# A change to a kernel

A Trainium2 kernel in raw Bass. Each change is traced through the code before it is run; then its result is given, and at the end why.

## The inputs

From the reference program:

~~~python
kernel_name = 'mk_conv_preact_d2_conv_nhwc128_r4_c935c3'
~~~

The reference program's inputs, by name, type and shape:

~~~text
x: float32 [16, 32, 32, 32]
L0_conv_ln_w: float32 [32]
L0_conv_ln_b: float32 [32]
L0_conv_Wq: float32 [32, 128]
L0_conv_Wk: float32 [32, 128]
L0_conv_Wv: float32 [32, 128]
L0_conv_Wg: float32 [32, 128]
L0_conv_bg: float32 [128]
L0_conv_Wo: float32 [128, 32]
L0_conv_bo: float32 [32]
L1_conv_alpha_in: float32 [1]
L1_conv_beta_in: float32 [1]
L1_conv_W_la: float32 [32, 32]
L1_conv_b_la: float32 [32]
L1_conv_W_ga: float32 [32, 32]
L1_conv_b_ga: float32 [32]
L1_conv_W_lb: float32 [32, 32]
L1_conv_b_lb: float32 [32]
L1_conv_W_gb: float32 [32, 32]
L1_conv_b_gb: float32 [32]
L1_conv_alpha_o: float32 [1]
L1_conv_beta_o: float32 [1]
L1_conv_W_go: float32 [32, 32]
L1_conv_b_go: float32 [32]
L1_conv_W_lo: float32 [32, 32]
L1_conv_b_lo: float32 [32]
~~~

## The kernel

This version passes the check below. Parts that the changes do not touch are left out, as marked.

~~~python
import concourse.bass as bass
from concourse import mybir
from contextlib import ExitStack
f32 = mybir.dt.float32
f16 = mybir.dt.float16
bf16 = mybir.dt.bfloat16
ACT = mybir.ActivationFunctionType
ALU = mybir.AluOpType
AX = mybir.AxisListType
N, L, D, H, C = 16, 32, 32, 8, 16
A2, A4 = 4, 8
SB = 4
NS = L // SB
QS = SB * A4
COLS = QS * N
HP = H // 2
EPS = 1e-5
HI, LO = 0, 1
def build(nc, x, ln_w, ln_b, Wq, Wk, Wv, Wg, bg, Wo, bo, al_in, be_in, W_la, b_la, W_ga, b_ga,
          W_lb, b_lb, W_gb, b_gb, al_o, be_o, W_go, b_go, W_lo, b_lo, out):
    ctx = ExitStack()
    with ctx:
        def sb(name, shape, dt=f32):
            return ctx.enter_context(nc.sbuf_tensor(name, shape, dt))
        sem_names = {}
        def sem(name):
            s = ctx.enter_context(nc.semaphore(name))
            sem_names[name] = s
            return s
# ... lines 30 to 37 left out
        Z = sb("Z", [128, 2, A4, 2, A2, D, SB], f16)
        t_sb = sb("t_sb", [128, 2, QS, H, N], f16)
        S_sb = sb("S_sb", [128, QS, A2, N])
        PP = sb("PP", [128, 2, QS, 128], f16)
        P2 = PP[:, 0].rearrange("p q (k m) -> p q k m", k=2)
        PT = PP[:, 1]
# ... lines 44 to 46 left out
        sums = sb("sums", [128, QS * A2])
# ... lines 48 to 79 left out
        ln_inv = sb("ln_inv", [128, A2 * SB])
        ln_mu = sb("ln_mu", [128, 2, A2 * SB])
        ln_var = sb("ln_var", [128, 2, A2 * SB])
        ln_ve = sb("ln_ve", [128, 2, A2 * SB])
        ln_rs = sb("ln_rs", [128, 2, A2 * SB])
        st1 = sb("st1", [128, 2, NS, N])
        w1_in = sb("w1_in", [128, A2, D])
        w2_in = sb("w2_in", [64, A2, D])
        w12_f = sb("w12_f", [128, 192])
        W1_bd = sb("W1_bd", [128, 2, 2, 2, D, A2], f16)
        Wgo_bd = sb("Wgo_bd", [128, 2, A2, D], f16)
        Wlo_bd = sb("Wlo_bd", [128, A2, D])
        b1_in = sb("b1_in", [128, 2, 2, D])
        b1_r = sb("b1_r", [128, 2, 2, 2, D])
        b1_s = sb("b1_s", [128, 3, 2, 2, D], bf16)
        B1 = sb("B1", [128, 2, 2, D, A2], bf16)
        ones_bf = sb("ones_bf", [128, 128], bf16)
        ones_col = sb("ones_col", [128, 1])
        col = sb("col", [128, 17])
# ... lines 99 to 101 left out
        (Bgo, Blo, Ain, Bin, Aout, Bout, V, RV, KR, KS, KT, CV, T0, BGH, RW, BOH, BLH) = range(17)
        gn_sq = th[:, :, :, :].rearrange("p k h c -> p (k h c)").rearrange("p (e m) -> p e m", e=A2)
        gn_x = [S_sb[:, 16 * k:16 * k + 16].rearrange("p q a n -> p (q a n)") for k in (0, 1)]
        z1 = [t_sb[:, k].rearrange("p q h i -> p (q h i)").rearrange("p (a n b) -> p a n b", a=A4, n=N)
              for k in (HI, LO)]
        z1f = [v.rearrange("p (f n b) -> p f n b", f=A4, n=4)
               for v in (zc[:, :, :, :, :].rearrange("p k a b d -> p (k a b d)"), sq[:, :])]
        a_buf = [u_sb[:, 2 * k:2 * k + 2].rearrange("p h q i -> p (h q i)")
                 .rearrange("p (c i) -> p c i", c=D) for k in (0, 1)]
        b_buf = [u_sb[:, 4 + 2 * k:6 + 2 * k].rearrange("p h q i -> p (h q i)")
                 .rearrange("p (c i) -> p c i", c=D) for k in (0, 1)]
        x_perm = u_sb[:, :, :, :].rearrange("p h q i -> p (h q i)").rearrange("p (b e d) -> p b e d", b=L, e=A2)
        bbd = [PP[:, :, :, :].rearrange("p k q m -> p (k q m)").bitcast(f32)
               .rearrange("p (n c j) -> p n c j", n=4, j=L), x_tok[:, :, :, :].rearrange("p a b c -> p (a b c)").rearrange("p (n c j) -> p n c j", n=4, j=L)]
        gt = [S_sb[:, 4 * k:4 * k + 4].rearrange("p q a n -> p (q a n)")
              .rearrange("p (m c a) -> p m (c a)", a=A2, m=2) for k in range(3)]
        x1_nfb = xT[:, :].rearrange("p (b f n) -> p b n f", f=A4, n=N)
        k_sb = og[:, :, :].rearrange("p h c -> p (h c)")
        kT = th[:, :, :, :].rearrange("p k h c -> p (k h c)")
        tg = Z[:, :, :, :, :, :, :].rearrange("p r f k e d b -> p (r f k e d b)").bitcast(f32)
        x2 = tg[:, 4096:8192]
        tg = tg[:, 0:4096]
        pair_n = lambda v, u: v[:, :, 2 * u:2 * u + 2]
        unit4 = lambda v, u: pair_n(v.rearrange("p (b n f) -> p b n f", n=N, f=A4), u)
        unit = lambda v, u: unit4(v, u).rearrange("p b n f -> p b (n f)")
# ... lines 127 to 131 left out
        zn_dram = nc.dram_tensor("zn_dram", [N, A4, NS, 2, A2, D * SB], f16, kind="Internal").ap()
        k_dram = nc.dram_tensor("k_dram", [D, A4, A2, N * L], f32, kind="Internal").ap()
        PS = [ctx.enter_context(nc.psum_tensor(f"PS{i}", [128, 512], f32)) for i in range(8)]
# ... lines 135 to 193 left out
        x1_sq = sem("x1_sq")
        x1_st = sem("x1_st")
        g2_ok = sem("g2_ok")
        g2_mm = sem("g2_mm")
        bbd_z = sem("bbd_z")
        z1_m = [sem("z1_m0"), sem("z1_m1")]
        z1_h = sem("z1_h")
        z1_l = [sem("z1_l0"), sem("z1_l1")]
        pj_mm = sem("pj_mm")
        pj_th = sem("pj_th")
        pj_ok = sem("pj_ok")
        bbd_ld = [sem("bbd_ld0"), sem("bbd_ld1")]
        k_mm = sem("k_mm")
        k_cp = sem("k_cp")
        k_sq = sem("k_sq")
        k_st = [sem("k_st0"), sem("k_st1")]
        kT_ld = [sem(f"kT_ld{g}") for g in range(4)]
        go_mm = sem("go_mm")
        go_th = sem("go_th")
# ... lines 213 to 221 left out
        LZ, LV = 7, 4
        LOOPS = (NS - 4) // 2
        UNITS = (0, 2, 4, 1, 3, 5, 6, 7)
        POOL_UNITS = (0, 2, 1, 3)
        NZ_MASKS, NZ_Z = 15, 3
        WTS, WTS2 = 16 * 9, 16 * 16
        def bcast(ap, axis, n):
            v = ap.unsqueeze(axis)
            return v.to_broadcast([n if i == axis else s for i, s in enumerate(v.shape)])
        edb = lambda z: z.rearrange("p e b d -> p e d b")
        def wait_zn(engine, j):
            if j == 0:
                engine.wait_ge(ln_0, LZ)
            else:
                engine.wait_ge(ln_z, LZ * j)
# ... lines 237 to 239 left out
        def sp_store(sp, j, par):
            wait_zn(sp, j)
            sp.dma_start(zn_dram.rearrange("n f s k e m -> (n f) s (k e m)")[:, bass.ds(j, 1)],
                         zn_tok[:, par].rearrange("p k e d b -> p (k e d b)").unsqueeze(1)).then_inc(zn_st[par], 16)
        def sp_period(sp, j, par, half, last=False):
            sp.wait_ge(zT_ok, j + 1)
            if j == 1:
                sp.wait_ge(s_mm, 4)
            for e in range(A2):
                rows = slice(D * e, D * e + D)
                sp.dma_start(zbd[rows, e], znT[rows]).then_inc(zbd_ld, 16)
            if not last:
                sp_store(sp, j + 1, 1 - par)
# ... lines 253 to 261 left out
        def k_store(engine, g):
            engine.wait_ge(k_cp, 2 * g + 2)
            src = k_sb.rearrange("p (s c m) -> p s c m", s=2, c=8)[:, g % 2]
            dst = k_dram[:, :, :, 128 * g:128 * g + 128]
            engine.dma_start(dst.rearrange("(c8 c4) f e m -> c4 (f e) c8 m", c4=4)
                             .rearrange("c4 i c8 m -> (c4 i) c8 m"), src).then_inc(k_st[g % 2], 16)
        def k_load(engine, g):
            engine.wait_ge(k_st[g % 2], 16 * (g // 2 + 1))
            for e in range(A2):
                engine.dma_start(kT.rearrange("p (f m) -> p f m", f=A4)[D * e:D * e + D, :, 128 * g:128 * g + 128],
                                 k_dram[:, :, e, 128 * g:128 * g + 128]).then_inc(kT_ld[g], 16)
# ... lines 273 to 306 left out
            def bbd_load(g):
                sp.wait_ge(pj_ok, 16 * (g + 1))
                if g == 0:
                    sp.wait_ge(bbd_z, 2)
                if g >= 2:
                    sp.wait_ge(k_mm, 2 * (g - 1))
                for n in range(4):
                    rows = slice(L * n, L * n + L)
                    sp.dma_start(bbd[g % 2][rows, n].rearrange("p c j -> p (c j)"),
                                 b_buf[g % 2][rows].rearrange("p c j -> p (c j)")).then_inc(bbd_ld[g % 2], 16)
# ... lines 317 to 334 left out
        def pool_ln_front(pool, j, par):
            z = zc[:, par].rearrange("p e b d -> p e (b d)").rearrange("p e (b d) -> p e b d", d=D)
            if j >= 2:
                wait_zn(pool, j - 2)
            nc.gpsimd.tensor_tensor(z, x_tok[:, :, bass.ds(j * SB, SB), :],
                                    bcast(bcast(gn_r[:, :], 1, SB), 1, A2), ALU.mult).then_inc(ln_z, 1)
            pool.wait_ge(ln_z, LZ * (j - 1) + 1)
            zf = zc[:, par].rearrange("p e b d -> p (e b) d")
            nc.gpsimd.tensor_tensor(zf, zf, bcast(gn_sh[:, :], 1, A2 * SB), ALU.add).then_inc(ln_z, 1)
        def pool_ln_back(pool, j, par):
            zf = zc[:, par].rearrange("p e b d -> p (e b) d")
            pool.wait_ge(ln_v, LV * (j + 1))
            nc.gpsimd.tensor_tensor(ln_rs[:, par], ln_ve[:, par], minus_half[:, 0:A2 * SB], ALU.pow).then_inc(ln_z, 1)
            pool.wait_ge(ln_z, LZ * (j - 1) + 3)
            nc.gpsimd.tensor_tensor(zf, zf, bcast(ln_rs[:, par], 2, D), ALU.mult).then_inc(ln_z, 1)
            pool.wait_ge(ln_z, LZ * (j - 1) + 4)
            nc.gpsimd.tensor_tensor(zf, zf, bcast(w_bc[:, :], 1, A2 * SB), ALU.mult).then_inc(ln_z, 1)
            pool.wait_ge(ln_z, LZ * (j - 1) + 5)
            nc.gpsimd.tensor_tensor(zf, zf, bcast(b_bc[:, :], 1, A2 * SB), ALU.add).then_inc(ln_z, 1)
        def pool_ln_low(pool, j, par):
            pool.wait_ge(ln_a, j + 1)
            nc.gpsimd.tensor_tensor(zn_tok[:, par, LO], edb(zc[:, par]), zn_tok[:, par, HI], ALU.subtract).then_inc(ln_z, 1)
        def pool_norm(pool, m, ks):
            pool.wait_ge(p_rec, 2 * m + ks[0] // 2 + 1)
            for k in ks:
                P = S_sb[:, 8 * k:8 * k + 8].rearrange("p q a n -> p (q a) n")
                nc.gpsimd.tensor_tensor(P, P, bcast(rden[:, 32 * k:32 * k + 32], 2, N), ALU.mult).then_inc(p_nrm, 1)
        def p_low(engine, ops, m, ks):
            for k in ks:
                P = S_sb[:, 8 * k:8 * k + 8].rearrange("p q a n -> p q (a n)")
                engine.wait_ge(p_hi, 4 * m + k + 1)
                ops.tensor_tensor(P2[:, 8 * k:8 * k + 8, LO], P, P2[:, 8 * k:8 * k + 8, HI],
                                  ALU.subtract).then_inc(p_lo, 1)
        def pool_sqx(pool, s):
            pool.wait_ge(x1_ok, s + 1)
            v = xT[:, bass.ds(s * COLS, COLS)]
            nc.gpsimd.tensor_tensor(sqx[:, :], v, v, ALU.mult).then_inc(x1_sq, 1)
        def pool_period(pool, j, par, tail=True, LN=True, stats=True):
            if LN and not (j == 0):
                pool_ln_front(pool, j + 1, 1 - par)
# ... lines 375 to 389 left out
        def z1_norm(engine, ops, g, done):
            for n in range(4 * g, 4 * g + 4):
                ops.tensor_scalar(z1f[g % 2][:, :, n % 4], xT[:, :].rearrange("p (b f n) -> p f b n", f=A4, n=N)[:, :, :, n],
                                  g2[:, 10, n:n + 1], g2[:, 11, n:n + 1], ALU.mult, ALU.add).then_inc(done, 1)
        def z1_low(engine, ops, g, done):
            halves = 2 if g == 0 else 1
            for k in range(halves):
                fs = slice(A4 // halves * k, A4 // halves * (k + 1))
                engine.wait_ge(z1_h, g + k + 1 + (g > 0))
                ops.tensor_tensor(z1[LO][:, fs, 4 * g:4 * g + 4], z1f[g % 2][:, fs], z1[HI][:, fs, 4 * g:4 * g + 4],
                                  ALU.subtract).then_inc(done, 1)
        def pool_clear2():
            zeros = lambda v: nc.gpsimd.memset(v, 0.0)
            zeros(B1[:, :, :, :, :].rearrange("p k m d e -> p (k m d e)").bitcast(f32))
            zeros(W1_bd[:, :, :, :, :, :].rearrange("p l k m d e -> p (l k m d e)").bitcast(f32))
            zeros(Wgo_bd[:, :, :, :].rearrange("p l e d -> p (l e d)").bitcast(f32))
            zeros(Wlo_bd[:, :, :].rearrange("p e d -> p (e d)"))
            nc.gpsimd.memset(ones_bf[:, :], 1.0)
            nc.gpsimd.memset(ones_col[:, :], 1.0)
            nc.gpsimd.memset(allsum[:, 0], 1.0 / (A2 * N * D))
            nc.gpsimd.memset(allsum[:, 1], 1.0 / (N * L * L * D)).then_inc(zeros_w2, 1)
        @block.gpsimd
        def _(pool):
            nc.gpsimd.memset(minus_half[:, :], -0.5).then_inc(zeros_z, 1)
# ... lines 414 to 458 left out
            nc.gpsimd.memset(bbd[0].rearrange("p n c j -> p (n c j)"), 0.0).then_inc(bbd_z, 1)
            pool.wait_ge(g2_ok, 15)
            z1_norm(pool, nc.gpsimd, 1, z1_m[1])
            pool.wait_ge(z1_l[0], 2)
            z1_norm(pool, nc.gpsimd, 2, z1_m[1])
            pool.wait_ge(z1_l[0], 3)
            z1_norm(pool, nc.gpsimd, 3, z1_m[1])
            z1_low(pool, nc.gpsimd, 2, z1_l[1])
            z1_low(pool, nc.gpsimd, 3, z1_l[1])
            pool.wait_ge(k_ok, 4)
            nc.gpsimd.tensor_tensor(col[:, KR:KR + 1], col[:, RV:RV + 1], minus_half[:, 0:1], ALU.pow).then_inc(rsq_k, 1)
            for u in POOL_UNITS:
                pool.wait_ge(lo_g, UNITS.index(u) + 1)
                nc.gpsimd.tensor_tensor(unit4(x2, u), unit4(x2, u), pair_n(x1_nfb, u), ALU.add).then_inc(x2_ok[0], 1)
        def act_ln_square(act, j, par):
            act.wait_ge(ln_v, LV * j + 2)
            nc.scalar.activation(sq[:, 0:512], zc[:, par].rearrange("p e b d -> p (e b d)"),
                                 ACT.Square).then_inc(ln_q, 1)
        def act_ln_high(act, j, par, half):
            if j == 0:
                act.wait_ge(ln_0, 6)
            else:
                act.wait_ge(ln_z, LZ * (j - 1) + 6)
            if j >= 2:
                act.wait_ge(zn_st[par], 16 * half)
            nc.scalar.copy(zn_tok[:, par, HI], edb(zc[:, par])).then_inc(ln_a, 1)
        def act_znT(act, j):
            if j == 1:
                act.wait_ge(zbd_ld, 64)
            act.wait_ge(zT_mm, j + 1)
            src = bank_w[:, :].bitcast(f16).rearrange("p (k n f) -> p k f n", f=A4, n=N)
            dst = znT[:, :, :].rearrange("p k c -> p (k c)").rearrange("p (k f n) -> p k f n", f=A4, n=N)
            nc.scalar.copy(dst, src).then_inc(zT_ok, 1)
        def act_weights(act):
            for r in range(2):
                nc.scalar.copy(Wv_p[:, r::2, r], wv_in[:, r::2]).then_inc(wprep_a, 1)
            act.wait_ge(wT_mm, 4)
            nc.scalar.mul(w12_f[:, 64:128], PS[6][:, 64:128], 0.5)
            nc.scalar.copy(w12_f[:, 0:64], PS[6][:, 0:64])
            nc.scalar.copy(w12_f[:, 128:192], PS[6][:, 128:192]).then_inc(wprep_a, 1)
# ... lines 499 to 501 left out
            def u_copies(ks):
                for k in ks:
                    act.wait_ge(u_mm, 8 * s + k + 1)
                    nc.scalar.copy(u_sb[:, :, 4 * k:4 * k + 4].rearrange("p h q i -> p q h i"),
                                   bank_u(k)[:, :].rearrange("p (q h i) -> p q h i", q=4, h=H)).then_inc(u_ok, 1)
            def p_high(ks):
                for k in ks:
                    act.wait_ge(p_nrm, 4 * m + k + 1)
                    if m >= 1:
                        act.wait_ge(pt_mm, 4 * (m - 1) + k + 1)
                    nc.scalar.copy(P2[:, 8 * k:8 * k + 8, HI],
                                   S_sb[:, 8 * k:8 * k + 8].rearrange("p q a n -> p q (a n)")).then_inc(p_hi, 1)
            def t_high(hs):
                for h in hs:
                    act.wait_ge(t_mm, H * j + h + 1)
                    nc.scalar.copy(t_sb[:, HI, :, h], bank_tg(h)[:, :].rearrange("p (q i) -> p q i", i=N)).then_inc(t_hi, 1)
            def exps(ks):
                for k in ks:
                    act.wait_ge(s_sub, 4 * j + k + 1)
                    v = S_sb[:, 8 * k:8 * k + 8].rearrange("p q a n -> p (q a n)")
                    nc.scalar.activation(v, v, ACT.Exp).then_inc(s_exp, 1)
            def gates(ks):
                for k in ks:
                    act.wait_ge(g_mm, HP * j + k + 1)
                    nc.scalar.activation(th[:, par, k], bank_tg(H + k)[:, :], ACT.Tanh, bias=bg_h[:, :],
                                         scale=0.5).then_inc(g_th, 1)
            def PT_copy(k):
                act.wait_ge(pt_mm, 4 * s + k + 1)
                nc.scalar.copy(PT[:, 8 * k:8 * k + 8].rearrange("p q m -> p (q m)"),
                               bank_b(k)[:, :].bitcast(f16)).then_inc(pt_ok[1], 1)
# ... lines 532 to 583 left out
        def _(act):
# ... lines 585 to 591 left out
            def xT_copy(i):
                act.wait_ge(xT_mm, i + 1)
                nc.scalar.copy(xT[:, COLS * i:COLS * i + COLS].rearrange("p (b f n) -> p b f n", f=A4, n=N),
                               PS[2 + i % 2][:, :].rearrange("p (b n f) -> p b f n", f=A4, n=N)).then_inc(xT_ok, 1)
# ... lines 596 to 629 left out
            nc.scalar.activation(sqx[:, :], xT[:, (NS - 1) * COLS:], ACT.Square).then_inc(x1_sq, 1)
            act.wait_ge(g2_ok, 12)
            nc.scalar.activation(g2[:, 6], g2[:, 5], ACT.Sqrt).then_inc(rsq, 1)
            nc.scalar.activation(scrap[:, 0:1], minus_half[:, 0:1], ACT.Tanh)
            def z1_high(g):
                if g == 0:
                    act.wait_ge(z1_m[0], 4)
                else:
                    act.wait_ge(z1_m[1], 4 * g)
                halves = 2 if g == 0 else 1
                for k in range(halves):
                    fs = slice(A4 // halves * k, A4 // halves * (k + 1))
                    nc.scalar.copy(z1[HI][:, fs, 4 * g:4 * g + 4], z1f[g % 2][:, fs]).then_inc(z1_h, 1)
            z1_high(0)
            def gates(g):
                for f in range(A4):
                    if A4 * g + f in (2, 6, 13):
                        z1_high((2, 6, 13).index(A4 * g + f) + 1)
                    i = A4 * g + f
                    act.wait_ge(pj_mm, i + 1)
                    if i >= 3:
                        act.wait_ge(pj_ok, 2 * (i - 2))
                    nc.scalar.activation(gt[i % 3].rearrange("p m x -> p (m x)"), PS[i % 3][:, 0:256],
                                         ACT.Tanh, scale=0.5).then_inc(pj_th, 1)
            def k_copies(g):
                if g == 0:
                    act.wait_ge(z1_l[1], 2)
                for h in range(2):
                    i = 2 * g + h
                    act.wait_ge(k_mm, i + 1)
                    if g >= 2:
                        act.wait_ge(k_st[g % 2], 16)
                    dst = k_sb.rearrange("p (s c m) -> p s c m", s=2, c=8)[:, g % 2, 4 * h:4 * h + 4]
                    nc.scalar.activation(dst.rearrange("p c m -> p (c m)"), PS[3 + i % 4][:, :], ACT.Identity,
                                         accum_out=ksum[:, 0, i:i + 1]).then_inc(k_cp, 1)
                    nc.scalar.activation(sq[:, 512 * h:512 * h + 512], PS[3 + i % 4][:, :], ACT.Square,
                                         accum_out=ksum[:, 1, i:i + 1]).then_inc(k_sq, 1)
# ... lines 667 to 672 left out
            k_copies(2)
            act.wait_ge(g2_ok, 9)
            def out_gates(js):
                for j in js:
                    act.wait_ge(go_mm, j + 1)
                    nc.scalar.activation(unit4(tg, j), unit_ps(PS[j % 3]), ACT.Tanh,
                                         bias=col[:, BGH:BGH + 1], scale=0.5).then_inc(go_th, 1)
            out_gates(range(0, 6))
            k_copies(3)
            out_gates((6, 7))
            act.wait_ge(k_ok, 8)
            for u in UNITS:
                act.wait_ge(lo_mm, UNITS.index(u) + 1)
                nc.scalar.activation(unit4(x2, u), unit_ps(bank_lo(u)), ACT.Identity, bias=col[:, CV:CV + 1], scale=col[:, KS:KS + 1]).then_inc(lo_s, 1)
            for i in range(0, NS, 2):
                act.wait_ge(x2_mm, i + 1)
                nc.scalar.copy(out_tok[:, :, SB * i:SB * i + SB].rearrange("p e b d -> p b e d"),
                               PS[1 + i % 3][:, :].rearrange("p (b e d) -> p b e d", b=SB, e=A2)).then_inc(x2_cp[0], 1)
        def dve_ln_centre(dve, j, par):
            z = zc[:, par].rearrange("p e b d -> p (e b) d")
            if j == 0:
                dve.wait_ge(ln_0, 2)
            else:
                dve.wait_ge(ln_z, LZ * (j - 1) + 2)
            nc.vector.tensor_reduce(ln_mu[:, par], z, op=ALU.add, axis=AX.X).then_inc(ln_v, 1)
            dve.wait_ge(ln_v, LV * j + 1)
            nc.vector.scalar_tensor_tensor(out=z, in0=bcast(ln_mu[:, par], 2, D), scalar=-1.0 / D, in1=z,
                                           op0=ALU.mult, op1=ALU.add).then_inc(ln_v, 1)
        def dve_ln_rstd(dve, j, par):
            dve.wait_ge(ln_q, j + 1)
            nc.vector.tensor_reduce(ln_var[:, par], sq[:, 0:512].rearrange("p (t d) -> p t d", d=D), op=ALU.add,
                                    axis=AX.X).then_inc(ln_v, 1)
            dve.wait_ge(ln_v, LV * j + 3)
            nc.vector.tensor_scalar(ln_ve[:, par], ln_var[:, par], 1.0 / D, EPS, ALU.mult, ALU.add).then_inc(ln_v, 1)
        def dve_sums(dve, m, ks):
            for k in ks:
                dve.wait_ge(s_exp, 4 * m + k + 1)
                nc.vector.tensor_reduce(sums[:, 32 * k:32 * k + 32], S_sb[:, 8 * k:8 * k + 8]
                                        .rearrange("p q a n -> p (q a) n"), op=ALU.add, axis=AX.X).then_inc(p_sum, 1)
        def dve_stats(dve, s):
            dve.wait_ge(x1_ok, s + 1)
            nc.vector.tensor_reduce(st1[:, 0, bass.ds(s, 1)].rearrange("p s n -> p (s n)"),
                                    xT[:, bass.ds(s * COLS, COLS)].rearrange("p (q n) -> p n q", n=N),
                                    op=ALU.add, axis=AX.X).then_inc(x1_st, 1)
            dve.wait_ge(x1_sq, s + 1)
            nc.vector.tensor_reduce(st1[:, 1, bass.ds(s, 1)].rearrange("p s n -> p (s n)"),
                                    sqx[:, :].rearrange("p (q n) -> p n q", n=N),
                                    op=ALU.add, axis=AX.X).then_inc(x1_st, 1)
        def dve_reciprocal(dve, m, half):
            dve.wait_ge(p_sum, 4 * m + 2 * half + 2)
            if m >= 1:
                dve.wait_ge(p_nrm, 4 * m)
            nc.vector.reciprocal(rden[:, 64 * half:64 * half + 64], sums[:, 64 * half:64 * half + 64]).then_inc(p_rec, 1)
        def dve_gate_weights(dve):
            dve.wait_ge(wprep_a, 6)
            nc.vector.tensor_tensor(Wg_s[:, LO], wg_in[:, :, :].rearrange("p h c -> p (h c)"), Wg_s[:, HI],
                                    ALU.subtract).then_inc(wprep, 1)
        def dve_period(dve, j, par, tail=True, B=True, A=True, LN=True, stats=True):
            s, m = j - 2, j - 1
            for i, k in enumerate((0, 2)):
                if B:
                    dve.wait_ge(pt_mm, 4 * s + k + 1)
                    nc.vector.tensor_copy(PT[:, 8 * k:8 * k + 8].rearrange("p q m -> p (q m)"),
                                          bank_b(k)[:, :].bitcast(f16)).then_inc(pt_ok[0], 1)
                if tail:
                    dve_sums(dve, m, (2 + i,))
# ... lines 739 to 749 left out
            def gate_o(ks):
                for k in ks:
                    dve.wait_ge(o_mm, HP * s + k + 1)
                    dve.wait_ge(g_th, HP * s + k + 1)
                    nc.vector.scalar_tensor_tensor(out=og[:, k], in0=th[:, par, k], scalar=1.0, in1=bank_o(k)[:, :],
                                                   op0=ALU.add, op1=ALU.mult).then_inc(o_ok, 1)
# ... lines 756 to 772 left out
            for k in range(4 if A else 0):
                S = bank_s(k)[:, :].rearrange("p (r n) -> p r n", n=N)
# ... lines 775 to 789 left out
                                               op0=ALU.add, op1=ALU.add).then_inc(x1_ok, 1)
        WP1 = 3 + 4 + 1 + 1
        WPREP2 = 16 + 12 + 1 + 5 + 3
        def dve_weights2(dve):
            dve.wait_ge(zeros_w2, 1)
            dve.wait_ge(wprep_a, 9)
            for g in range(A2):
                rows = slice(D * g, D * g + D)
                for kind in range(2):
                    nc.vector.tensor_copy(W1_bd[rows, HI, kind, :, :, g].rearrange("p m d -> p (m d)"),
                                          w12_f[rows, 64 * kind:64 * kind + 64]).then_inc(wprep2, 1)
                nc.vector.tensor_copy(Wgo_bd[rows, HI, g], w12_f[rows, 128:160]).then_inc(wprep2, 1)
                nc.vector.tensor_copy(Wlo_bd[rows, g], w12_f[rows, 160:192]).then_inc(wprep2, 1)
            dve.wait_ge(wprep2, 16)
            for g in range(A2):
                rows = slice(D * g, D * g + D)
                for kind in range(2):
                    nc.vector.tensor_tensor(W1_bd[rows, LO, kind, :, :, g].rearrange("p m d -> p (m d)"),
                                            w12_f[rows, 64 * kind:64 * kind + 64],
                                            W1_bd[rows, HI, kind, :, :, g].rearrange("p m d -> p (m d)"),
                                            ALU.subtract).then_inc(wprep2, 1)
                nc.vector.tensor_tensor(Wgo_bd[rows, LO, g], w12_f[rows, 128:160], Wgo_bd[rows, HI, g],
                                        ALU.subtract).then_inc(wprep2, 1)
        def dve_biases2(dve):
            dve.wait_ge(wts2_in, WTS2)
            nc.vector.tensor_scalar(b1_in[:, 1], b1_in[:, 1], 0.5, None, ALU.mult).then_inc(wprep2, 1)
            n = 16 + 12 + 1
            rest = b1_in[:, :, :, :]
            for r in range(3):
# ... lines 819 to 831 left out
        def zero(v):
            return nc.vector.memset(v, 0.0)
        @block.vector
        def _(dve):
# ... lines 836 to 838 left out
            def gn_reduce(out, v):
                return nc.vector.tensor_reduce(out, v.rearrange("p (b d) -> p d b", d=D), op=ALU.add, axis=AX.X)
# ... lines 841 to 886 left out
            dve.wait_ge(ln_a, 1)
            nc.vector.tensor_tensor(zn_tok[:, 0, LO], edb(zc[:, 0]), zn_tok[:, 0, HI], ALU.subtract).then_inc(ln_0, 1)
            dve.wait_ge(wprep_a, 4)
            for g in range(A2):
# ... lines 891 to 896 left out
            dve.wait_ge(wts_in, WTS)
            nc.vector.tensor_scalar(Wo_h[:, :], wo_in[:, :], 0.5, None, ALU.mult).then_inc(wprep, 1)
            dve_ln_rstd(dve, 1, 1)
            for j in range(3):
# ... lines 901 to 907 left out
            def step(n, ins):
                ins.then_inc(g2_ok, 1)
                dve.wait_ge(g2_ok, n)
            dve.wait_ge(x1_st, 2 * NS)
            step(1, nc.vector.tensor_reduce(g2[:, 0:2], st1[:, :, :, :].rearrange("p k s n -> p k n s"),
                                            op=ALU.add, axis=AX.X))
            dve.wait_ge(g2_mm, 1)
            mean, mean_sq = PS[0][:, 0:N], PS[0][:, N:2 * N]
            step(2, nc.vector.tensor_copy(g2[:, 2], mean))
            step(3, nc.vector.tensor_tensor(g2[:, 4], g2[:, 2], g2[:, 2], ALU.mult))
            nc.vector.scalar_tensor_tensor(out=g2[:, 5], in0=mean_sq, scalar=EPS, in1=g2[:, 4],
                                           op0=ALU.add, op1=ALU.subtract).then_inc(g2_ok, 1)
            nc.vector.tensor_tensor(g2[:, 8], mean_sq, g2[:, 4], ALU.subtract).then_inc(g2_ok, 1)
            dve.wait_ge(g2_ok, 4)
            step(6, nc.vector.reciprocal(g2[:, 7], g2[:, 5]))
            step(7, nc.vector.tensor_tensor(g2[:, 9], g2[:, 8], g2[:, 7], ALU.mult))
            step(8, nc.vector.tensor_reduce(col[:, V:V + 1], g2[:, 9], op=ALU.add, axis=AX.X))
            nc.vector.tensor_scalar(col[:, BGH:BGH + 1], col[:, Bgo:Bgo + 1], 0.5, None, ALU.mult).then_inc(g2_ok, 1)
            dve.wait_ge(g2_mm, 2)
            step(10, nc.vector.tensor_scalar(col[:, RV:RV + 1], PS[1][:, 0:1], EPS, None, ALU.add))
            step(11, nc.vector.reciprocal(col[:, T0:T0 + 1], col[:, RV:RV + 1]))
            step(12, nc.vector.tensor_scalar(g2[:, 5], g2[:, 7], col[:, T0:T0 + 1], None, ALU.mult))
            dve.wait_ge(rsq, 2)
            step(13, nc.vector.tensor_scalar(g2[:, 10], g2[:, 6], col[:, Ain:Ain + 1], None, ALU.mult))
            step(14, nc.vector.scalar_tensor_tensor(out=g2[:, 4], in0=g2[:, 2], scalar=-1.0, in1=g2[:, 10],
                                                    op0=ALU.mult, op1=ALU.mult))
            step(15, nc.vector.tensor_scalar(g2[:, 11], g2[:, 4], col[:, Bin:Bin + 1], None, ALU.add))
            z1_norm(dve, nc.vector, 0, z1_m[0])
            z1_low(dve, nc.vector, 0, z1_l[0])
            dve.wait_ge(g2_mm, 3)
            nc.vector.tensor_copy(col[:, RW:RW + 1], PS[2][:, 0:1]).then_inc(g2_ok, 1)
            nc.vector.tensor_scalar(col[:, BOH:BOH + 1], col[:, Bout:Bout + 1], 0.5, None, ALU.mult).then_inc(g2_ok, 1)
            nc.vector.tensor_scalar(col[:, BLH:BLH + 1], col[:, Blo:Blo + 1], 0.5, None, ALU.mult).then_inc(g2_ok, 1)
            for i in range(4 * A4):
                g, f = divmod(i, A4)
                if f == 0 and g >= 2:
                    dve.wait_ge(k_mm, 2 * (g - 1))
                    dve.wait_ge(bbd_ld[g % 2], 64 * (g // 2))
                dve.wait_ge(pj_th, i + 1)
                lin = PS[i % 3][:, 256:512].rearrange("p (m c a) -> p m c a", a=A2, m=2)
                for m, dst in ((0, a_buf), (1, b_buf)):
                    nc.vector.scalar_tensor_tensor(out=dst[g % 2][:, :, A2 * f:A2 * f + A2],
                                                   in0=gt[i % 3][:, m].rearrange("p (c a) -> p c a", a=A2),
                                                   scalar=1.0, in1=lin[:, m], op0=ALU.add,
                                                   op1=ALU.mult).then_inc(pj_ok, 1)
                if i == 2:
                    z1_low(dve, nc.vector, 1, z1_l[0])
            def kstep(n, ins):
                ins.then_inc(k_ok, 1)
                dve.wait_ge(k_ok, n)
            dve.wait_ge(k_cp, 8)
            dve.wait_ge(k_sq, 8)
            kstep(1, nc.vector.tensor_reduce(ksum2[:, :], ksum[:, :, :], op=ALU.add, axis=AX.X))
            dve.wait_ge(ks_mm, 1)
            kstep(2, nc.vector.tensor_copy(g2[:, 0, 0:2], PS[7][:, 0:2]))
            kstep(3, nc.vector.scalar_tensor_tensor(out=col[:, V:V + 1], in0=g2[:, 0, 0:1], scalar=g2[:, 0, 0:1],
                                                    in1=g2[:, 0, 1:2], op0=ALU.mult, op1=ALU.subtract))
# ... lines 965 to 967 left out
            kstep(6, nc.vector.tensor_scalar(col[:, KS:KS + 1], col[:, KR:KR + 1], col[:, Aout:Aout + 1], 0.5,
                                             ALU.mult, ALU.mult))
            dve.wait_ge(g2_ok, 18)
            kstep(7, nc.vector.tensor_scalar(col[:, KT:KT + 1], col[:, KS:KS + 1], col[:, T0:T0 + 1],
                                             col[:, BOH:BOH + 1], ALU.mult, ALU.add))
# ... lines 973 to 982 left out
            for i in range(1, NS, 2):
                dve.wait_ge(x2_mm, i + 1)
                nc.vector.tensor_copy(out_tok[:, :, SB * i:SB * i + SB].rearrange("p e b d -> p b e d"),
                                      PS[1 + i % 3][:, :].rearrange("p (b e d) -> p b e d", b=SB, e=A2)
                                      ).then_inc(x2_cp[1], 1)
        def mm(o, l, r, start=True, stop=True):
            return nc.tensor.matmul(o, l, r, start=start, stop=stop)
        def split_mm(o, wt, mv):
            mm(o, wt[HI], mv[HI], True, False)
            mm(o, wt[LO], mv[HI], False, False)
            return mm(o, wt[HI], mv[LO], False, True)
        def pe_znT(pe, j, par):
            wait_zn(pe, j)
            if j >= 3:
                pe.wait_ge(x1_ok, j - 2)
            zt = bank_w[:, :].bitcast(f16)
            tok = zn_tok[:, par].rearrange("p k e d b -> p k (e d) b")
            for k in (HI, LO):
                for b in range(SB):
                    at = 128 * (SB * k + b)
                    last = nc.tensor.transpose(zt[:, at:at + 128], tok[:, k, :, b], ident16[:, :])
            last.then_inc(zT_mm, 1)
        def pe_t(pe, j, hs=range(H)):
            if hs[0] == 0:
                pe.wait_ge(zT_ok, j + 1)
            for h in hs:
                if h >= 3:
                    pe.wait_ge(t_lo, H * j + h - 2)
                elif j >= 1:
                    pe.wait_ge(g_th, HP * (j - 1) + h + 2)
                split_mm(bank_tg(h)[:, :], [A_bd[:, k, h].rearrange("p e d -> p (e d)") for k in (HI, LO)],
                         [znT[:, k] for k in (HI, LO)]).then_inc(t_mm, 1)
        def pe_gate(pe, j, ks):
            for k in ks:
                if k < 3:
                    pe.wait_ge(t_lo, H * j + H - 2 + k)
                else:
                    pe.wait_ge(g_th, HP * j + 1)
            for n, (w, z) in enumerate(((HI, HI), (LO, HI), (HI, LO))):
                for k in ks:
                    rows = slice(D * k, D * k + D)
                    last = mm(bank_tg(H + k)[:, :], Wg_s[rows, w], znT[rows, z], n == 0, n == 2)
                    if n == 2:
                        last.then_inc(g_mm, 1)
# ... lines 1027 to 1042 left out
        def pe_PT(pe, s, ks):
            if ks[0] == 0 and s >= 1:
                pe.wait_ge(o_ok, HP * s)
            for k in ks:
                pe.wait_ge(p_lo, 4 * s + k + 1)
                if k >= 2:
                    pe.wait_ge(pt_ok[k % 2], 2 * s + 1)
                for q in range(8 * k, 8 * k + 8):
                    last = nc.tensor.transpose(bank_b(k)[:, :].bitcast(f16)[:, 128 * (q % 8):128 * (q % 8) + 128],
                                               P2[:, q].rearrange("p k m -> p (k m)"), ident16[:, :])
                last.then_inc(pt_mm, 1)
# ... lines 1054 to 1067 left out
        def pe_o(pe, s):
            pe.wait_ge(u_ok, 8 * (s + 1))
            for r in range(2):
                for c in range(HP):
                    for k in range(A2):
                        rows = slice(D * k, D * k + D)
                        last = mm(bank_o(k)[32 * c:32 * c + 32],
                                  Wv_p[rows, 2 * c + r].rearrange("p r c -> p (r c)"),
                                  u_sb[rows, 2 * c + r].rearrange("p q i -> p (q i)"), r == 0, r == 1)
                        if r == 1 and c == HP - 1:
                            last.then_inc(o_mm, 1)
        def pe_out(pe, s):
            for k in range(A2):
                pe.wait_ge(o_ok, HP * s + k + 1)
                last = mm(bank_w[D * k:D * k + D], Wo_h[:, :], og[:, k])
            last.then_inc(w_mm, 1)
# ... lines 1084 to 1117 left out
        def _(pe):
            pe.wait_ge(wts_in, WTS)
            pe.wait_ge(zeros_z, NZ_MASKS)
            for k in range(2):
                last = nc.tensor.transpose(PS[4][:, D * k:D * k + D], wq_in[:, k], ident[0:D, 0:D])
            last.then_inc(wT_mm, 1)
            pe.wait_ge(gn_ok, 4)
            mm(PS[0][:, 0:2 * D], seqsum[:, :], gn_sum[:, :, :].rearrange("p k d -> p (k d)")).then_inc(gn_mm, 1)
            pe.wait_ge(xp_ok, A2)
            for i in range(NS):
                if i >= 2:
                    pe.wait_ge(xT_ok, i - 1)
                for b in range(SB):
                    last = nc.tensor.transpose(PS[2 + i % 2][:, 128 * b:128 * b + 128],
                                               x_perm[:, SB * i + b].rearrange("p e d -> p (e d)"), ident[:, :])
                last.then_inc(xT_mm, 1)
                if i == 5:
                    pe_znT(pe, 0, 0)
                if i == 4:
                    pe.wait_ge(wprep, 3)
                    for h in range(H):
                        last = mm(PS[1][:, D * h:D * h + D], wqTm[:, h], wkT[:, :])
                    last.then_inc(wT_mm, 1)
            pe.wait_ge(wts2_in, WTS2)
            nc.tensor.transpose(PS[6][:, 0:128], w1_in[:, :, :].rearrange("p g d -> p (g d)"),
# ... lines 1143 to 1150 left out
                for i in range(2):
                    pe_period(pe, 2 * it + 3 + i, 1 - i, it + i)
            for j in range(NS - 1, NS + 2):
                pe_period(pe, j, j % 2, j // 2 - 1, A=j < NS)
            pe.wait_ge(wprep2, WPREP2)
            pe.wait_ge(g2_ok, 1)
            mm(PS[0][:, 0:2 * N], chsum[:, :], g2[:, 0:2].rearrange("p k n -> p (k n)")).then_inc(g2_mm, 1)
            pe.wait_ge(g2_ok, 8)
            mm(PS[1][:, 0:1], allsum[:, 0], col[:, V:V + 1]).then_inc(g2_mm, 1)
            mm(PS[2][:, 0:1], Wlo_bd[:, :, :].rearrange("p e d -> p (e d)"), ones_col[:, :]).then_inc(g2_mm, 1)
            pe.wait_ge(g2_ok, 10)
            def project(g):
                for f in range(A4):
                    i = A4 * g + f
                    news = f == 0 or i == A4 // 2
                    if i == 2:
                        pe.wait_ge(g2_ok, 16)
                    if i >= 3:
                        pe.wait_ge(pj_ok, 2 * (i - 2))
                    o = PS[i % 3][:, :]
                    zz = [z1[p][:, f, 4 * g:4 * g + 4].rearrange("p n b -> p (n b)") for p in (HI, LO)]
                    W = [W1_bd[:, p].rearrange("p k m d e -> p (k m d e)") for p in (HI, LO)]
                    mm(o, ones_bf[:, :], B1[:, :, :, :, :].rearrange("p k m d e -> p (k m d e)"), True, False)
                    if news:
                        pe.wait_ge(z1_h, 1 + f // 4 if g == 0 else g + 2)
                    mm(o, zz[HI], W[HI], False, False)
                    mm(o, zz[HI], W[LO], False, False)
                    if news:
                        pe.wait_ge(z1_l[g // 2], (1 + f // 4, 3, 1, 2)[g])
                    mm(o, zz[LO], W[HI], False, True).then_inc(pj_mm, 1)
            def triangle(g):
                pe.wait_ge(bbd_ld[g % 2], 64 * (g // 2 + 1))
                for h in range(2):
                    i = 2 * g + h
                    if i >= 4:
                        pe.wait_ge(k_sq, i - 3)
                    for c in range(16 * h, 16 * h + 16):
                        c8, c4 = divmod(c, 4)
                        last = mm(PS[3 + i % 4][L * c4:L * c4 + L, 128 * (c8 % 4):128 * (c8 % 4) + 128],
                                  a_buf[g % 2][:, c], bbd[g % 2][:, :, c])
                    last.then_inc(k_mm, 1)
            project(0)
            project(1)
            triangle(0)
            project(2)
            triangle(1)
            project(3)
            triangle(2)
            def out_gates(js):
                for j in js:
                    if j < 3:
                        pe.wait_ge(pj_ok, 64)
                    else:
                        pe.wait_ge(go_th, j - 2)
                    split_mm(PS[j % 3][:, :], [Wgo_bd[:, p].rearrange("p e d -> p (e d)") for p in (HI, LO)],
                             [z1_u(p, j) for p in (HI, LO)]
                             ).then_inc(go_mm, 1)
            out_gates(range(0, 6))
            triangle(3)
            out_gates((6,))
            pe.wait_ge(k_ok, 1)
            mm(PS[7][:, 0:2], allsum[:, 1], ksum2[:, :]).then_inc(ks_mm, 1)
            out_gates((7,))
            def lo(u):
                mm(bank_lo(u)[:, :], Wlo_bd[:, :, :].rearrange("p e d -> p (e d)"), kT_u(u)).then_inc(lo_mm, 1)
            for u, engine_sem, n in ((0, k_ok, 2),
                                     (2, go_th, 8),
# ... lines 1218 to 1222 left out
            for i in range(NS):
# ... lines 1224 to 1228 left out
                for b in range(SB):
                    at = 128 * (SB * i + b)
                    last = nc.tensor.transpose(PS[1 + i % 3][:, 128 * b:128 * b + 128], x2[:, at:at + 128], ident[:, :])
                last.then_inc(x2_mm, 1)
_INS = ["x", "L0_conv_ln_w", "L0_conv_ln_b", "L0_conv_Wq", "L0_conv_Wk", "L0_conv_Wv", "L0_conv_Wg", "L0_conv_bg",
        "L0_conv_Wo", "L0_conv_bo", "L1_conv_alpha_in", "L1_conv_beta_in", "L1_conv_W_la", "L1_conv_b_la",
        "L1_conv_W_ga", "L1_conv_b_ga", "L1_conv_W_lb", "L1_conv_b_lb", "L1_conv_W_gb", "L1_conv_b_gb",
        "L1_conv_alpha_o", "L1_conv_beta_o", "L1_conv_W_go", "L1_conv_b_go", "L1_conv_W_lo", "L1_conv_b_lo"]
def kernel(**inputs):
# ... lines 1238 to 1242 left out
    for name in _INS:
        a = _np.ascontiguousarray(inputs[name])
        arrays[f"in_{name}"] = a
        args.append(nc.dram_tensor(f"in_{name}", a.shape, mybir.dt.from_np(a.dtype), kind="ExternalInput").ap())
    out = nc.dram_tensor("out_x", (N, L, L, D), f32, kind="ExternalOutput").ap()
# ... lines 1248 to 1251 left out
~~~

## The check

Each version is built for the chip and then run in the instruction-level simulator with its race detector on. The run must end, and the outputs must be finite and agree with the reference within bounds. A version can fail by a data race, a semaphore race, a deadlock, NaN or inf, wrong values, a read of memory that it has not written, or a refusal by the build. The simulator fills memory that was never written with NaN and refuses most reads of bytes that still belong to an earlier tile. The race detector takes semaphore waits and drains, with what follows from them, as order. Queue order serves between TensorE's matmuls and transposes, except in the row-tile case below; on another engine it does not order a compute instruction's write after an earlier compute instruction's read, whatever the distance. It also counts as data races, when nothing orders them, two engines on one PSUM bank and 32-partition quadrant, reads included; two matmuls from different row tiles of one tiling mode into one bank and quadrant; and two Pool instructions in which different Q7 cores both read or both write the same 16 partitions, the cores being counted from each operand's start partition. A wait on an engine's compute instruction covers its earlier compute instructions. Most reads of SBUF or PSUM bytes last written under another tensor's name are refused, padding included.

## Change 1, to the kernel above

~~~diff
--- before.py
+++ after.py
@@ -86,7 +86,7 @@
         w1_in = sb("w1_in", [128, A2, D])
         w2_in = sb("w2_in", [64, A2, D])
         w12_f = sb("w12_f", [128, 192])
-        W1_bd = sb("W1_bd", [128, 2, 2, 2, D, A2], f16)
+        W1_p = sb("W1_p", [128, 2, 2, 2, D, 2], f16)
         Wgo_bd = sb("Wgo_bd", [128, 2, A2, D], f16)
         Wlo_bd = sb("Wlo_bd", [128, A2, D])
         b1_in = sb("b1_in", [128, 2, 2, D])
@@ -114,7 +114,8 @@
         bbd = [PP[:, :, :, :].rearrange("p k q m -> p (k q m)").bitcast(f32)
                .rearrange("p (n c j) -> p n c j", n=4, j=L), x_tok[:, :, :, :].rearrange("p a b c -> p (a b c)").rearrange("p (n c j) -> p n c j", n=4, j=L)]
         gt = [S_sb[:, 4 * k:4 * k + 4].rearrange("p q a n -> p (q a n)")
-              .rearrange("p (m c a) -> p m (c a)", a=A2, m=2) for k in range(3)]
+              .rearrange("p (m c a) -> p m (c a)", a=A2, m=2) for k in range(4)]
+        bank_p = lambda i: PS[(0, 1, 2, 7)[i % 4]]
         x1_nfb = xT[:, :].rearrange("p (b f n) -> p b n f", f=A4, n=N)
         k_sb = og[:, :, :].rearrange("p h c -> p (h c)")
         kT = th[:, :, :, :].rearrange("p k h c -> p (k h c)")
@@ -200,6 +201,7 @@
         z1_h = sem("z1_h")
         z1_l = [sem("z1_l0"), sem("z1_l1")]
         pj_mm = sem("pj_mm")
+        pj_ph = sem("pj_ph")
         pj_th = sem("pj_th")
         pj_ok = sem("pj_ok")
         bbd_ld = [sem("bbd_ld0"), sem("bbd_ld1")]
@@ -401,7 +403,7 @@
         def pool_clear2():
             zeros = lambda v: nc.gpsimd.memset(v, 0.0)
             zeros(B1[:, :, :, :, :].rearrange("p k m d e -> p (k m d e)").bitcast(f32))
-            zeros(W1_bd[:, :, :, :, :, :].rearrange("p l k m d e -> p (l k m d e)").bitcast(f32))
+            zeros(W1_p[:, :, :, :, :, :].rearrange("p l k m d e -> p (l k m d e)").bitcast(f32))
             zeros(Wgo_bd[:, :, :, :].rearrange("p l e d -> p (l e d)").bitcast(f32))
             zeros(Wlo_bd[:, :, :].rearrange("p e d -> p (e d)"))
             nc.gpsimd.memset(ones_bf[:, :], 1.0)
@@ -647,9 +649,9 @@
                         z1_high((2, 6, 13).index(A4 * g + f) + 1)
                     i = A4 * g + f
                     act.wait_ge(pj_mm, i + 1)
-                    if i >= 3:
-                        act.wait_ge(pj_ok, 2 * (i - 2))
-                    nc.scalar.activation(gt[i % 3].rearrange("p m x -> p (m x)"), PS[i % 3][:, 0:256],
+                    if i >= 4:
+                        act.wait_ge(pj_ok, 2 * (i - 3))
+                    nc.scalar.activation(gt[i % 4].rearrange("p m x -> p (m x)"), bank_p(i)[:, 0:256],
                                          ACT.Tanh, scale=0.5).then_inc(pj_th, 1)
             def k_copies(g):
                 if g == 0:
@@ -796,7 +798,7 @@
             for g in range(A2):
                 rows = slice(D * g, D * g + D)
                 for kind in range(2):
-                    nc.vector.tensor_copy(W1_bd[rows, HI, kind, :, :, g].rearrange("p m d -> p (m d)"),
+                    nc.vector.tensor_copy(W1_p[rows, HI, kind, :, :, g % 2].rearrange("p m d -> p (m d)"),
                                           w12_f[rows, 64 * kind:64 * kind + 64]).then_inc(wprep2, 1)
                 nc.vector.tensor_copy(Wgo_bd[rows, HI, g], w12_f[rows, 128:160]).then_inc(wprep2, 1)
                 nc.vector.tensor_copy(Wlo_bd[rows, g], w12_f[rows, 160:192]).then_inc(wprep2, 1)
@@ -804,9 +806,9 @@
             for g in range(A2):
                 rows = slice(D * g, D * g + D)
                 for kind in range(2):
-                    nc.vector.tensor_tensor(W1_bd[rows, LO, kind, :, :, g].rearrange("p m d -> p (m d)"),
+                    nc.vector.tensor_tensor(W1_p[rows, LO, kind, :, :, g % 2].rearrange("p m d -> p (m d)"),
                                             w12_f[rows, 64 * kind:64 * kind + 64],
-                                            W1_bd[rows, HI, kind, :, :, g].rearrange("p m d -> p (m d)"),
+                                            W1_p[rows, HI, kind, :, :, g % 2].rearrange("p m d -> p (m d)"),
                                             ALU.subtract).then_inc(wprep2, 1)
                 nc.vector.tensor_tensor(Wgo_bd[rows, LO, g], w12_f[rows, 128:160], Wgo_bd[rows, HI, g],
                                         ALU.subtract).then_inc(wprep2, 1)
@@ -934,24 +936,24 @@
             step(15, nc.vector.tensor_scalar(g2[:, 11], g2[:, 4], col[:, Bin:Bin + 1], None, ALU.add))
             z1_norm(dve, nc.vector, 0, z1_m[0])
             z1_low(dve, nc.vector, 0, z1_l[0])
-            dve.wait_ge(g2_mm, 3)
-            nc.vector.tensor_copy(col[:, RW:RW + 1], PS[2][:, 0:1]).then_inc(g2_ok, 1)
-            nc.vector.tensor_scalar(col[:, BOH:BOH + 1], col[:, Bout:Bout + 1], 0.5, None, ALU.mult).then_inc(g2_ok, 1)
-            nc.vector.tensor_scalar(col[:, BLH:BLH + 1], col[:, Blo:Blo + 1], 0.5, None, ALU.mult).then_inc(g2_ok, 1)
             for i in range(4 * A4):
                 g, f = divmod(i, A4)
                 if f == 0 and g >= 2:
                     dve.wait_ge(k_mm, 2 * (g - 1))
                     dve.wait_ge(bbd_ld[g % 2], 64 * (g // 2))
                 dve.wait_ge(pj_th, i + 1)
-                lin = PS[i % 3][:, 256:512].rearrange("p (m c a) -> p m c a", a=A2, m=2)
+                lin = bank_p(i)[:, 256:512].rearrange("p (m c a) -> p m c a", a=A2, m=2)
                 for m, dst in ((0, a_buf), (1, b_buf)):
                     nc.vector.scalar_tensor_tensor(out=dst[g % 2][:, :, A2 * f:A2 * f + A2],
-                                                   in0=gt[i % 3][:, m].rearrange("p (c a) -> p c a", a=A2),
+                                                   in0=gt[i % 4][:, m].rearrange("p (c a) -> p c a", a=A2),
                                                    scalar=1.0, in1=lin[:, m], op0=ALU.add,
                                                    op1=ALU.mult).then_inc(pj_ok, 1)
                 if i == 2:
                     z1_low(dve, nc.vector, 1, z1_l[0])
+            dve.wait_ge(g2_mm, 3)
+            nc.vector.tensor_copy(col[:, RW:RW + 1], PS[0][:, 0:1]).then_inc(g2_ok, 1)
+            nc.vector.tensor_scalar(col[:, BOH:BOH + 1], col[:, Bout:Bout + 1], 0.5, None, ALU.mult).then_inc(g2_ok, 1)
+            nc.vector.tensor_scalar(col[:, BLH:BLH + 1], col[:, Blo:Blo + 1], 0.5, None, ALU.mult).then_inc(g2_ok, 1)
             def kstep(n, ins):
                 ins.then_inc(k_ok, 1)
                 dve.wait_ge(k_ok, n)
@@ -1157,27 +1159,40 @@
             mm(PS[0][:, 0:2 * N], chsum[:, :], g2[:, 0:2].rearrange("p k n -> p (k n)")).then_inc(g2_mm, 1)
             pe.wait_ge(g2_ok, 8)
             mm(PS[1][:, 0:1], allsum[:, 0], col[:, V:V + 1]).then_inc(g2_mm, 1)
-            mm(PS[2][:, 0:1], Wlo_bd[:, :, :].rearrange("p e d -> p (e d)"), ones_col[:, :]).then_inc(g2_mm, 1)
             pe.wait_ge(g2_ok, 10)
+            def bias1(i):
+                if i >= 4:
+                    pe.wait_ge(pj_ok, 2 * (i - 3))
+                mm(bank_p(i)[:, :], ones_bf[:, :], B1[:, :, :, :, :].rearrange("p k m d e -> p (k m d e)"), True, False)
+            def tile1(i, r, w, z, stop):
+                g, f = divmod(i, A4)
+                rows = slice(64 * r, 64 * r + 64)
+                return mm(bank_p(i)[:, :].rearrange("p (x e) -> p x e", e=A2)[:, :, 2 * r:2 * r + 2],
+                          z1[z][rows, f, 4 * g:4 * g + 4].rearrange("p n b -> p (n b)"),
+                          W1_p[rows, w].rearrange("p k m d e -> p (k m d) e"), False, stop)
             def project(g):
-                for f in range(A4):
-                    i = A4 * g + f
-                    news = f == 0 or i == A4 // 2
-                    if i == 2:
-                        pe.wait_ge(g2_ok, 16)
-                    if i >= 3:
-                        pe.wait_ge(pj_ok, 2 * (i - 2))
-                    o = PS[i % 3][:, :]
-                    zz = [z1[p][:, f, 4 * g:4 * g + 4].rearrange("p n b -> p (n b)") for p in (HI, LO)]
-                    W = [W1_bd[:, p].rearrange("p k m d e -> p (k m d e)") for p in (HI, LO)]
-                    mm(o, ones_bf[:, :], B1[:, :, :, :, :].rearrange("p k m d e -> p (k m d e)"), True, False)
-                    if news:
-                        pe.wait_ge(z1_h, 1 + f // 4 if g == 0 else g + 2)
-                    mm(o, zz[HI], W[HI], False, False)
-                    mm(o, zz[HI], W[LO], False, False)
-                    if news:
-                        pe.wait_ge(z1_l[g // 2], (1 + f // 4, 3, 1, 2)[g])
-                    mm(o, zz[LO], W[HI], False, True).then_inc(pj_mm, 1)
+                for i in range(A4 * g, A4 * g + A4, 2):
+                    f = i % A4
+                    for phase in range(2):
+                        for w, z in ((HI, HI), (LO, HI), (HI, LO)):
+                            if phase == 0 and w == HI and f in (0, 4):
+                                if z == HI:
+                                    pe.wait_ge(z1_h, 1 + f // 4 if g == 0 else g + 2)
+                                else:
+                                    pe.wait_ge(z1_l[g // 2], (1 + f // 4, 3, 1, 2)[g])
+                            for k in range(2):
+                                last = tile1(i + k, k ^ phase, w, z, phase == 1 and z == LO)
+                                if z == LO:
+                                    last.then_inc((pj_ph, pj_mm)[phase], 1)
+                        if phase == 0 and i + 2 < 4 * A4:
+                            bias1(i + 2)
+                            bias1(i + 3)
+                        elif phase == 0:
+                            pe.wait_ge(pj_ok, 2 * (i - 1))
+                            mm(PS[0][:, 0:1], Wlo_bd[:, :, :].rearrange("p e d -> p (e d)"),
+                               ones_col[:, :]).then_inc(g2_mm, 1)
+                        if phase == 0:
+                            pe.wait_ge(pj_ph, i + 2)
             def triangle(g):
                 pe.wait_ge(bbd_ld[g % 2], 64 * (g // 2 + 1))
                 for h in range(2):
@@ -1189,6 +1204,8 @@
                         last = mm(PS[3 + i % 4][L * c4:L * c4 + L, 128 * (c8 % 4):128 * (c8 % 4) + 128],
                                   a_buf[g % 2][:, c], bbd[g % 2][:, :, c])
                     last.then_inc(k_mm, 1)
+            bias1(0)
+            bias1(1)
             project(0)
             project(1)
             triangle(0)
@@ -1198,6 +1215,8 @@
             triangle(2)
             def out_gates(js):
                 for j in js:
+                    if j == 0:
+                        pe.wait_ge(g2_ok, 16)
                     if j < 3:
                         pe.wait_ge(pj_ok, 64)
                     else:
~~~

### Trace

**Step 1, the hunks in order.**
- `W1_bd [128,2,2,2,D,A2]` becomes `W1_p [128,2,2,2,D,2]`: 2048 to 1024 bytes per partition.
- `gt` gains a fourth slot, `S_sb[:, 12:16]`; `bank_p(i)` picks PS 0, 1, 2, 7.
- New semaphore `pj_ph`.
- Pool's clear names `W1_p`.
- ACT `gates`: modulus 4, `pj_ok` wait `2*(i-3)` from i=4.
- DVE weight copies and low parts go to column `g % 2`.
- DVE: the RW/BOH/BLH block moves behind the projection loop and reads PS[0]; the loop uses `gt[i % 4]` and `bank_p`.
- PE: the Wlo column-sum matmul moves into the last pair; `bias1`, `tile1` and a pairwise `project` in two phases.
- `bias1(0)`, `bias1(1)` come before `project(0)`; `out_gates(0)` waits `g2_ok` 16.

**Step 2, weights.** A2=4. Blocks g=0,1 lie on rows 0-63, g=2,3 on rows 64-127, each in column g%2. Every row also holds one zero column. Pool's `zeros(W1_p...bitcast(f32))` covers all 512 f16 values, and DVE waits `zeros_w2` 1 before its copies. Increments stay 4*(2+1+1)=16, then 12. The low part waits `wprep2` 16 before reading HI. PE waits `WPREP2` before projecting. Every byte is written under the new name.

**Step 3, shapes and columns.** In `tile1`, the stationary operand is z1 rows 64r..64r+63 by 4*32=128 columns. The moving operand is [64, 128, 2], and the output is PS viewed [128, 128, 4] with e sliced 2r..2r+1, again [128, 128, 2]. Column order (k m d e) matches the old one, since x=(k m d). Local column 0 or 1 of half r is e=2r or 2r+1, so the block diagonal is preserved. K=64 starts at partition 0 or 64, both legal tile starts. Output is fp32 in one bank, 256 columns. The three products HI·HI, LO·HI and HI·LO occur once per half.

**Step 4, accumulate bits.** `bias1` writes all 512 columns of 128 partitions with start=True. The six later writes have start=False and add where the bit is set. The bias for another tile uses another bank, so its clear does no harm. Is a missing stop on the phase-0 columns a fault? Phase 1 carries stop on the other half only. The PSUM page of the Trainium skill says last_mm acts the same as no flag; the numbers do not depend on it.

**Step 5, row tiles in one bank.** Pair i=0: phase 0 gives tile 0 row tile 0 in PS[0], and tile 1 row tile 1 in PS[1]. Phase 1 swaps: tile 0 row tile 1 in PS[0]. That would clash with phase 0, but `pe.wait_ge(pj_ph, i + 2)` stands between them. `pj_ph` gains two per pair: 2 after pair 0, 16 after pair 14, 32 after pair 30. The required value is the full total at each point, so both phase-0 chains are complete. Phase 1 of pair i and phase 0 of pair i+2 use disjoint banks, e.g. {0,1} and {2,7}. Three successive writes to one bank within a phase share one row tile.

**Step 6, the full-array bias against the half tiles.** `bias1(0)` writes PS[0] with K=128, then `tile1(0, 0, ...)` follows with K=64 without a wait. Is that a crossing of row tiles? The check's conflict names different row tiles of one tiling mode; the bias is in the full mode and spans both row groups. TensorE matmuls start and complete in program order by the Trainium skill's PSUM page. The conflict term is not met, though this is the least firmly settled place.

**Step 7, bank reuse.** `bias1(i)` waits `pj_ok` 2*(i-3), the count after tile i-4. `bias1(4)`, issued in pair 2, waits 2: tile 0 consumed. `bias1(17)` in pair 14 waits 28: tile 13. `bias1(31)` in pair 28 waits 56: tile 27. DVE waits `pj_th` before it reads, so ACT's read is covered too. ACT waits `pj_mm` i+1, incremented in phase 1 in the order i, i+1. These are from different row tiles, yet TensorE completes in program order, so the count means tile i is done; phase 0 of both was already waited for.

**Step 8, first use of banks.** PS[0] statistics are read by `g2_ok` 5 and PS[1] by step 10; PE waits `g2_ok` 10 before either bias. PS[2] and PS[7] may hold period data. `g2_ok` 1 follows `x1_st` 2*NS, whose last reduce waits `x1_sq` NS, the closing ACT square, so earlier ACT and DVE reads are covered. Triangles use PS 3-6 only. `ks_mm` writes PS[7] after PE has passed `pj_ok` 64.

**Step 9, gt[3].** ACT writes S_sb q 12-15, 256 fp32 values, the same size as the other slots. Softmax readers of that range finish before the statistics chain, as they do for gt[0..2] in the same tensor. Reuse at i=4 waits `pj_ok` 2, tile 0 read. Middle trip i=16 waits 26, tile 12. Closed.

**Step 10, z1 waits.** g=0: f=0 waits `z1_h` 1 and `z1_l[0]` 1; f=4 waits 2 and 2. g=1: 3 and 3; g=2: `z1_h` 4, `z1_l[1]` 1; g=3: 5 and 2. Pairs do not straddle f=4 or a group edge. The phase-0 waits cover phase 1.

**Step 11, deadlock.** Can a bias wait be circular? Pair 6 waits for tiles 4 and 5, issued complete in pair 4. ACT at i=6 waits `z1_m[1]` 8, fed by Pool after `z1_l[0]` 2, which DVE gave before its loop. At i=13 it needs 12, fed after `z1_l[0]` 3, which DVE gives after tile 2, itself needing `z1_h` 3 from ACT before tile 2. DVE at i=16 waits `k_mm` 2, triangle(0), issued before project(2); pair 14 only needs tiles 12 and 13. DVE at i=24 waits `k_mm` 4, triangle(1), before project(3); pair 22 needs tiles 20 and 21. The exact ACT interleaving with `k_copies` is left out, but it is not altered, and PE's new bias waits reach back only to the preceding pair.

**Step 12, the moved sum.** At i=30, phase 0, PE waits `pj_ok` 58: tile 28, last user of PS[0], is consumed. The Wlo matmul writes PS[0] column 0 and gives `g2_mm` 3. Tiles 30 and 31 are in PS[2] and PS[7]. DVE reads PS[0] after its loop with `g2_mm` 3, giving `g2_ok` 16. `out_gates(0)` waits `g2_ok` 16 before rewriting PS[0]. That wait is not circular: DVE needs only tiles already issued. BOH's reader waits `g2_ok` 18, still reached before the kstep chain. ACT's and Pool's `g2_ok` waits are at most 15, unaffected.

**Step 13, weighing.** No fault has been followed to a failure. The riskiest new access is phase 1's write from the other row tile into the bank of phase 0, closed by `pe.wait_ge(pj_ph, i + 2)`. Remaining doubt lies in the unwaited full-array bias before the half tiles. The forecast is a pass.

Verdict before the run: it passes the check (chance of passing: 83 in 100).

### Result

The version passed the check.

## Why change 1 passed

A near version failed with a data race:

~~~text
PsumBankConflict: PSUM bank conflict (core 0): PE WRITE(PS0) and the earlier PE WRITE(PS0) both use PSUM bank 0, partitions 0-31, and nothing orders them: the earlier instruction is PE instruction #2230 and engine PE is only synchronized with PE instructions through #2223. PSUM collision: two Tensor Engine matmuls from different row tiles (stationary operands at SBUF partitions 0 and 64, tiling mode 64x128) write the same PSUM bank quadrant (partitions 0-127 and 0-127) without ordering. The PE array runs different row tiles of one tiling mode concurrently; on trn2 this is NRT error 1004 (PSUM_COLLISION) at 4 or more fp32 columns per matmul and silently wrong sums at 1-2 columns.
[cut]
~~~

From that version to this one:

~~~diff
--- before.py
+++ after.py
@@ -202,4 +202,5 @@
         z1_l = [sem("z1_l0"), sem("z1_l1")]
         pj_mm = sem("pj_mm")
+        pj_ph = sem("pj_ph")
         pj_th = sem("pj_th")
         pj_ok = sem("pj_ok")
@@ -1164,10 +1165,10 @@
                     pe.wait_ge(pj_ok, 2 * (i - 3))
                 mm(bank_p(i)[:, :], ones_bf[:, :], B1[:, :, :, :, :].rearrange("p k m d e -> p (k m d e)"), True, False)
-            def tile1(i, r, w, z):
+            def tile1(i, r, w, z, stop):
                 g, f = divmod(i, A4)
                 rows = slice(64 * r, 64 * r + 64)
                 return mm(bank_p(i)[:, :].rearrange("p (x e) -> p x e", e=A2)[:, :, 2 * r:2 * r + 2],
                           z1[z][rows, f, 4 * g:4 * g + 4].rearrange("p n b -> p (n b)"),
-                          W1_p[rows, w].rearrange("p k m d e -> p (k m d) e"), False, z == LO)
+                          W1_p[rows, w].rearrange("p k m d e -> p (k m d) e"), False, stop)
             def project(g):
                 for i in range(A4 * g, A4 * g + A4, 2):
@@ -1181,7 +1182,7 @@
                                     pe.wait_ge(z1_l[g // 2], (1 + f // 4, 3, 1, 2)[g])
                             for k in range(2):
-                                last = tile1(i + k, k ^ phase, w, z)
-                                if phase == 1 and z == LO:
-                                    last.then_inc(pj_mm, 1)
+                                last = tile1(i + k, k ^ phase, w, z, phase == 1 and z == LO)
+                                if z == LO:
+                                    last.then_inc((pj_ph, pj_mm)[phase], 1)
                         if phase == 0 and i + 2 < 4 * A4:
                             bias1(i + 2)
@@ -1191,4 +1192,6 @@
                             mm(PS[0][:, 0:1], Wlo_bd[:, :, :].rearrange("p e d -> p (e d)"),
                                ones_col[:, :]).then_inc(g2_mm, 1)
+                        if phase == 0:
+                            pe.wait_ge(pj_ph, i + 2)
             def triangle(g):
                 pe.wait_ge(bbd_ld[g % 2], 64 * (g // 2 + 1))
~~~

The riskiest place is phase 1 of `project`. In phase 0, `tile1(i + k, k ^ phase, ...)` writes tile i from rows 0-63 and tile i+1 from rows 64-127. Phase 1 swaps the halves, so each bank is written from the other row tile. The columns are disjoint, but bank and quadrants are the same.

The line that keeps it right is `pe.wait_ge(pj_ph, i + 2)`. Phase 0 adds two increments per pair, on its last matmul into each bank. The required value is therefore the full total: 2 at i=0, 16 at i=14, 32 at i=30.

The near version had neither `pj_ph` nor this wait. Its message names two PE writes of PS0 with stationary operands at partitions 0 and 64, mode 64x128, with PE synchronized only through #2223 while the earlier write is #2230. Likely these are a phase-0 and a phase-1 `tile1`. The full-array `bias1` matmuls issued between the phases did not order them for the checker.

The deciding rule comes from the message and the PSUM page: different row tiles of one mode may not write one bank and quadrant unordered. The same page says matmuls start and complete in program order, yet it reports error 1004 or wrong sums for this case, so queue order is no protection. Neither version's chip run is shown (not run).

The trace in hindsight. The forecast was right. Step 5 decided it: it found the phase swap in one bank and closed it with the wait, and its counts 2, 16 and 32 recount correctly.



The pass settles step 6 for the checker: the full-array bias followed by half-array matmuls is not reported. It settles nothing about the chip there. Step 7 leans on program-order completion across row tiles for `pj_mm`; the checker accepted it.

Step 8's last readers of PS[2] and PS[7], and step 9's last softmax readers of the `gt[3]` bytes, rested partly on left-out period lines. So did part of step 11's ACT interleaving. The pass settles these in the simulator.

To carry over. When a matmul is split by contraction rows into row tiles of one tiling mode that write one PSUM bank and quadrant, find a wait or an explicit drain between the last write of one row tile and the first of the other, and check that a wait's value covers that last write; for the checker, disjoint columns, queue order or a full-array matmul in between do not replace it.
